# A change to a kernel

A Trainium2 kernel in Tile. Each change is traced through the code before it is run; then its result is given, and at the end why.

## The inputs

The reference program's inputs, by name, type and shape:

~~~text
L0_attn_x: float32 [2, 2048, 256]
L0_attn_lambdas: float32 [6, 1, 1, 256]
L0_attn_k_A: float32 [256, 64]
L0_attn_k_B: float32 [64, 256]
L0_attn_g_A: float32 [256, 128]
L0_attn_g_B: float32 [128, 256]
L0_attn_w_A: float32 [256, 64]
L0_attn_w_B: float32 [64, 256]
L0_attn_w_miu: float32 [1, 1, 256]
L0_attn_a_A: float32 [256, 64]
L0_attn_a_B: float32 [64, 256]
L0_attn_a_time: float32 [1, 1, 256]
L0_attn_x_A: float32 [256, 192]
L0_attn_x_B: float32 [6, 32, 256]
L0_attn_x_miu: float32 [1, 1, 256]
L0_attn_x_time: float32 [4, 64]
L0_attn_gn_gamma: float32 [256]
L0_attn_gn_beta: float32 [256]
L0_attn_rW: float32 [256, 256]
L0_attn_kW: float32 [256, 256]
L0_attn_vW: float32 [256, 256]
L0_attn_oW: float32 [256, 256]
L0_ffn_wi: float32 [1024, 256]
L0_ffn_bi: float32 [1024]
L0_ffn_wo: float32 [256, 1024]
L0_ffn_bo: float32 [256]
L0_ffn_lora_A: float32 [8, 16, 256]
L0_ffn_lora_B: float32 [8, 1024, 16]
L0_ffn_gate_w: float32 [8, 256]
L0_ffn_gate_b: float32 [8]
~~~

## The kernel

This version passes the check below. Parts that the changes do not touch are left out, as marked.

~~~python
import math
from contextlib import ExitStack
import concourse.bass as bass
import concourse.tile as tile
from concourse import mybir
from concourse.masks import make_identity
from concourse._compat import with_exitstack
F32 = mybir.dt.float32
U8 = mybir.dt.uint8
AF = mybir.ActivationFunctionType
ALU = mybir.AluOpType
AX = mybir.AxisListType
P = 128
# ... lines 14 to 25 stand in the diff
def timemix_gated_by_lora_experts(ctx: ExitStack, tc: tile.TileContext, a: dict, out: bass.AP):
    nc = tc.nc
    PS = bass.MemoryType.PSUM
    const = ctx.enter_context(tc.tile_pool(name="const", bufs=1))
    wp = ctx.enter_context(tc.tile_pool(name="weights", bufs=1))
    hold = ctx.enter_context(tc.tile_pool(name="hold", bufs=1))
    sb2 = ctx.enter_context(tc.tile_pool(name="sb2", bufs=2))
# ... lines 33 to 54 stand in the diff
    nc.sync.dma_start(out=cvec, in_=a["cvec"].rearrange("(m p) j -> p m j", p=P))
    gateb = const.tile([P, E], F32, name="gateb")
    nc.sync.dma_start(out=gateb, in_=a["gate_b"].partition_broadcast(P))
    def weight(name, rows=P):
        src = a[name]
        k, n = src.shape[0] // rows, src.shape[1]
        t = wp.tile([rows, k, n], F32, name=f"w_{name}")
        nc.sync.dma_start(out=t, in_=src.rearrange("(k p) n -> p k n", p=rows))
        return t
    gwT = weight("gateT")
    xA = weight("x_A")
    xB = weight("x_B", 96)
    rWT = weight("rWT")
    wkA = weight("wkA")
    wkB = weight("wkB")
    kWT = weight("kWT")
    load_x(1)
    aA = weight("a_A")
    aB = weight("a_B", 64)
    vWT = weight("vWT")
    gA = weight("g_A")
    gB = weight("g_B")
    oWT = weight("oWT")
    lAT = weight("lAT")
    lBT = weight("lBT")
    wiT = weight("wiT")
    woT = weight("woT")
    biT = const.tile([P, DFF // P], F32, name="biT")
    nc.sync.dma_start(out=biT, in_=a["bi"].rearrange("(k p) -> p k", p=P), allow_slow_non_contiguous=True)
    gamma = const.tile([P, C], F32, name="gamma")
    nc.sync.dma_start(out=gamma, in_=a["gn_gamma"].partition_broadcast(P))
    beta = const.tile([P, C], F32, name="beta")
    nc.sync.dma_start(out=beta, in_=a["gn_beta"].partition_broadcast(P))
    bo2 = const.tile([P, C], F32, name="bo2")
    nc.sync.dma_start(out=bo2, in_=a["bo"].partition_broadcast(P))
# ... lines 90 to 116 stand in the diff
        d = len(ap.shape)
        if d == 2:
            return ap.rearrange("p (n w h) -> p n w h", w=2, h=h)[:, :, which, :]
        return ap.rearrange("p m (n w h) -> p m n w h", w=2, h=h)[:, :, :, which, :]
    xtsel = const.tile([P, 2, H], F32, name="xtsel")
    nc.gpsimd.memset(xtsel, 0.0)
    for c in range(2):
        for par in range(2):
            rows = slice(64 * par, 64 * par + 64)
            nc.vector.tensor_copy(xtsel[rows, c, 2 * c + par : 2 * c + par + 1],
                                  cvec[rows, c, CV["x_time"] : CV["x_time"] + 1])
# ... lines 128 to 150 stand in the diff
        st = sb1.tile([P, NK, 6], F32, tag="bst", name=f"bst{i}")
        mv = sb1.tile([P, NK, 2], F32, tag="bmv", name=f"bmv{i}")
        for k in range(NK):
            nc.vector.bn_stats(st[:, k, :], xt[:, k, :])
            nc.vector.bn_aggr(mv[:, k, :], st[:, k, :])
        rstd = sb1.tile([P, NK], F32, tag="rstd", name=f"rstd{i}")
        nc.vector.tensor_scalar(rstd, mv[:, :, 1], LN_EPS, None, ALU.add)
        nc.scalar.activation(rstd, rstd, AF.Sqrt)
        nc.vector.reciprocal(rstd, rstd)
        xn = t512("ta", f"xn{i}", 4)
        for k in range(NK):
            nc.vector.tensor_scalar(xn[:, k, :], xt[:, k, :], mv[:, k, 0:1], rstd[:, k : k + 1],
                                    ALU.subtract, ALU.mult)
        yield
        xTp = psf(f"xTp{i}").rearrange("p (c t) -> p c t", c=2)
# ... lines 166 to 181 stand in the diff
                                           ALU.mult, ALU.add)
        yield
        lgp = psf(f"lgp{i}")[:, : NK * E].rearrange("p (k e) -> p k e", e=E)
        for k in range(NK):
            for c in range(2):
                nc.tensor.matmul(lgp[:, k, :], xT[:, c, k * P : (k + 1) * P], gwT[:, c, :],
                                 start=(c == 0), stop=(c == 1))
        lg = sb1.tile([P, NK, E], F32, tag="lg", name=f"lg{i}")
        nc.vector.tensor_tensor(lg, lgp, gateb.unsqueeze(1).broadcast_to([P, NK, E]), ALU.add)
        yield
        mixp = psf(f"mixp{i}").rearrange("p (m t) -> p m t", m=2)
        for m in range(2):
            for c in range(2):
                nc.tensor.matmul(mixp[:96, m, :], xA[:, c, m * 96 : (m + 1) * 96], xm[:, c, :],
                                 start=(c == 0), stop=(c == 1))
        mix = sb1.tile([96, 2, SUP], F32, tag="mix", name=f"mix{i}")
        nc.scalar.activation(mix, mixp[:96], AF.Tanh)
        mx = sb1.tile([P, NK], F32, tag="mx", name=f"mx{i}")
        nc.vector.tensor_reduce(mx, lg, AX.X, ALU.max)
        for k in range(NK):
            nc.vector.tensor_scalar(lg[:, k, :], lg[:, k, :], mx[:, k : k + 1], LOG_TINY,
                                    ALU.subtract, ALU.max)
        ex = sb1.tile([P, NK, E], F32, tag="ex", name=f"ex{i}")
        nc.scalar.activation(ex, lg, AF.Exp)
        yield
        gt = sb1.tile([P, NK, E, E], F32, tag="gt", name=f"gt{i}")
        ge = sb1.tile([P, NK, E, E], F32, tag="ge", name=f"ge{i}")
        other = lg.unsqueeze(2).broadcast_to([P, NK, E, E])
        own = lg.unsqueeze(3).broadcast_to([P, NK, E, E])
        nc.vector.tensor_tensor(gt, other, own, ALU.is_gt)
        nc.vector.tensor_tensor(ge, other, own, ALU.is_ge)
        nc.vector.tensor_tensor(ge, ge, lower.unsqueeze(1).broadcast_to([P, NK, E, E]), ALU.mult)
        nc.vector.tensor_tensor(gt, gt, ge, ALU.max)
        rank = sb1.tile([P, NK, E], F32, tag="rank", name=f"rank{i}")
        nc.vector.tensor_reduce(rank, gt, AX.X, ALU.add)
        oh = q["oh"] = sb2.tile([P, NK, 2, E], F32, tag="oh", name=f"oh{i}")
        for s in range(2):
            nc.vector.tensor_scalar(oh[:, :, s, :], rank, float(s), None, ALU.is_equal)
        den = sb1.tile([P, NK], F32, tag="den", name=f"den{i}")
        nc.vector.tensor_reduce(den, ex, AX.X, ALU.add)
        nc.vector.reciprocal(den, den)
        nc.vector.scalar_tensor_tensor(ex, rank, 2.0, ex, ALU.is_lt, ALU.mult)
        vsum = q["vsum"] = sb2.tile([P, NK], F32, tag="vsum", name=f"vsum{i}")
        nc.vector.tensor_reduce(vsum, ex, AX.X, ALU.add)
        nc.vector.tensor_tensor(vsum, vsum, den, ALU.mult)
        yield
        def mixed(g):
            r0, m = 32 * (g % 3), g // 3
            mp = psf(f"miu{i}_{g}").rearrange("p (c t) -> p c t", c=2)
            for c in range(2):
                nc.tensor.matmul(mp[:, c, :], xB[r0 : r0 + 32, m, c * P : (c + 1) * P],
                                 mix[r0 : r0 + 32, m, :], start=True, stop=True)
            xd = t512("ta", f"xd{i}_{g}", 4)
            for c in range(2):
                nc.vector.scalar_tensor_tensor(xd[:, c, :], mp[:, c, :], cv("lam", c, g), dx[:, c, :],
                                               ALU.add, ALU.mult)
            nc.gpsimd.tensor_add(xd, xd, xT)
            return xd
        def project(w, src, name, extra=None):
            p = psf(name).rearrange("p (c t) -> p c t", c=2)
# ... lines 242 to 249 left out
        AR = q["AR"] = sb2.tile([P, 2, 516], F32, tag="AR", name=f"AR{i}", bufs=3)
        BK = q["BK"] = sb2.tile([P, 2, 2 * SUP], F32, tag="BK", name=f"BK{i}", bufs=3)
        rv = AR[:, 1, 1:513].rearrange("p (c t) -> p c t", c=2)
        av = AR[:, 0, 0:512].rearrange("p (c t) -> p c t", c=2)
        bv = BK[:, 0, :].rearrange("p (c t) -> p c t", c=2)
        kv = BK[:, 1, :].rearrange("p (c t) -> p c t", c=2)
# ... lines 256 to 259 left out
        wkp = psf(f"wkp{i}")[:, :SUP]
# ... lines 261 to 264 left out
        wk = sb1.tile([P, SUP], F32, tag="wk", name=f"wk{i}")
# ... lines 266 to 270 left out
        kraw = sb1.tile([P, 2, SUP], F32, tag="kraw", name=f"kraw{i}")
        nc.scalar.copy(kraw, kp)
        ksq = t512("ta", f"ksq{i}", 4)
        nc.gpsimd.tensor_mul(ksq, kraw, kraw)
        yield
        nc.scalar.copy(rv, project(rWT, xr, f"rp{i}"))
        yield
        zp = psf(f"zp{i}").rearrange("p (c t) -> p c t", c=2)
        for co in range(2):
            nc.tensor.matmul(zp[:, co, :], wkB[0:64, 0, co * P : (co + 1) * P], wk[0:64, :], start=True, stop=True)
        dec = q["dec"] = sb2.tile([P, 2 * SUP], F32, tag="dec", name=f"dec{i}")
        dec3 = dec.rearrange("p (c t) -> p c t", c=2)
        for co in range(2):
            nc.scalar.activation(dec3[:, co, :], zp[:, co, :], AF.Sigmoid, bias=cv("w_miu", co))
        nc.vector.tensor_scalar(dec, dec, 2.0**-114, math.exp(-0.5), ALU.max, ALU.mult)
        yield
        ssp = psf(f"ssp{i}")[:, :SUP]
        for c in range(2):
            nc.tensor.matmul(ssp, ones, ksq[:, c, :], start=(c == 0), stop=(c == 1))
        rn = sb1.tile([P, SUP], F32, tag="rn", name=f"rn{i}")
        nc.vector.tensor_scalar(rn, ssp, 1e-24, None, ALU.max)
        nc.vector.reciprocal(rn, rn)
        yield
        xa = mixed(4)
        yield
        aap = psf(f"aap{i}")[:64, :SUP]
        for c in range(2):
            nc.tensor.matmul(aap, aA[:, c, :], xa[:, c, :], start=(c == 0), stop=(c == 1))
        aa = sb1.tile([64, SUP], F32, tag="aa", name=f"aa{i}")
        nc.scalar.copy(aa, aap)
        yield
        xg = mixed(5)
        yield
        agp = psf(f"agp{i}").rearrange("p (c t) -> p c t", c=2)
        for co in range(2):
            nc.tensor.matmul(agp[:, co, :], aB[:, 0, co * P : (co + 1) * P], aa, start=True, stop=True)
        ag = sb1.tile([P, 2, SUP], F32, tag="ag", name=f"ag{i}")
        for co in range(2):
            nc.scalar.activation(ag[:, co, :], agp[:, co, :], AF.Sigmoid, bias=cv("a_time", co))
        yield
        ggp = psf(f"ggp{i}")[:, :SUP]
        for c in range(2):
            nc.tensor.matmul(ggp, gA[:, c, :], xg[:, c, :], start=(c == 0), stop=(c == 1))
        gg = q["gg"] = sb2.tile([P, SUP], F32, tag="gg", name=f"gg{i}", bufs=3)
        nc.scalar.activation(gg, ggp, AF.Tanh)
        yield
        xv = mixed(3)
        yield
        vp = psf(f"vp{i}").rearrange("p (k c) -> p k c", k=NK)
        for k in range(NK):
            for c in range(2):
                nc.tensor.matmul(vp[:, k, :], xv[:, c, k * P : (k + 1) * P], vWT[:, c, :],
                                 start=(c == 0), stop=(c == 1))
        V = q["V"] = sb2.tile([P, NK, C], F32, tag="V", name=f"V{i}", bufs=3)
        nc.scalar.copy(V, vp)
        nc.scalar.activation(rn, rn, AF.Sqrt)
        sq = t512("ta", f"sq{i}", 4)
        nc.scalar.activation(sq, dec3, AF.Sqrt)
        yield
        kn = t512("ta", f"kn{i}", 4)
        nc.gpsimd.tensor_mul(kn, kraw, rn.unsqueeze(1).broadcast_to([P, 2, SUP]))
        nc.scalar.mul(av, kn, -1.0)
        nc.vector.scalar_tensor_tensor(bv, ag, 2.0, kn, ALU.mult, ALU.mult)
# ... lines 334 to 344 stand in the diff
            for c in range(2):
                nc.tensor.matmul(bop[:, k, :], rk[:, c, k * P : (k + 1) * P], xtsel[:, c, :],
                                 start=(c == 0), stop=(c == 1))
        bon = q["bon"] = sb2.tile([P, NK * H], F32, tag="bon", name=f"bon{i}", bufs=3)
        nc.vector.tensor_copy(bon, bop.rearrange("p k h -> p (k h)"))
        yield
# ... lines 351 to 381 stand in the diff
            first = bpv[:, :, 0:1].unsqueeze(1).broadcast_to([P, 2, np_, h])
            second = bpv[:, :, 1:2].unsqueeze(1).broadcast_to([P, 2, np_, h])
            qa = runs(AR[:, :, 0 : 2 * SUP], h, 1)
# ... lines 385 to 513 stand in the diff
            return t.rearrange("p k (h j) -> p (k h) j", j=HS)
        def per_head(t):
            return t.unsqueeze(2).broadcast_to([P, KH, HS])
        gmean = sb1.tile([P, KH], F32, tag="gmean", name=f"gmean{i}")
        nc.vector.tensor_reduce(gmean, heads(Y), AX.X, ALU.add)
        nc.vector.tensor_scalar(gmean, gmean, 1.0 / HS, None, ALU.mult)
        nc.vector.tensor_tensor(heads(Y), heads(Y), per_head(gmean), ALU.subtract)
        ysq = t512("tc", f"ysq{i}")
        nc.scalar.activation(ysq, Y, AF.Square)
        yield
        gvar = sb1.tile([P, KH], F32, tag="gvar", name=f"gvar{i}")
        nc.vector.tensor_reduce(gvar, heads(ysq), AX.X, ALU.add)
        nc.vector.tensor_scalar(gvar, gvar, 1.0 / HS, GN_EPS, ALU.mult, ALU.add)
        nc.scalar.activation(gvar, gvar, AF.Sqrt)
        nc.vector.reciprocal(gvar, gvar)
        nc.vector.tensor_tensor(heads(Y), heads(Y), per_head(gvar), ALU.mult)
        nc.gpsimd.tensor_mul(Y, Y, gamma.unsqueeze(1).broadcast_to([P, NK, C]))
        nc.gpsimd.tensor_add(Y, Y, beta.unsqueeze(1).broadcast_to([P, NK, C]))
        bonv = t512("tc", f"bonv{i}")
        nc.gpsimd.tensor_mul(heads(bonv), heads(V), per_head(q["bon"]))
        nc.gpsimd.tensor_add(Y, Y, bonv)
        yield
        yield
        gp = psf(f"gp{i}").rearrange("p (k c) -> p k c", k=NK)
        for k in range(NK):
            nc.tensor.matmul(gp[:, k, :], q["gg"][:, k * P : (k + 1) * P], gB[:, 0, :], start=True, stop=True)
        nc.vector.tensor_tensor(Y, Y, gp, ALU.mult)
        yield
        ygp = psf(f"ygp{i}").rearrange("p (c t) -> p c t", c=2)
        for c in range(2):
            for k in range(NK):
                nc.tensor.transpose(ygp[:, c, k * P : (k + 1) * P], Y[:, k, c * P : (c + 1) * P], ident)
        yg = t512("tc", f"yg{i}")
        nc.scalar.copy(yg, ygp)
        yield
        op = psf(f"op{i}").rearrange("p (k c) -> p k c", k=NK)
        for k in range(NK):
            for c in range(2):
                nc.tensor.matmul(op[:, k, :], yg[:, c, k * P : (k + 1) * P], oWT[:, c, :],
                                 start=(c == 0), stop=(c == 1))
# ... lines 554 to 560 stand in the diff
        q = data[i]
        xT, oh, vsum = q["xT"], q["oh"], q["vsum"]
        lap = psf(f"lap{i}")[:, : NK * P].rearrange("p (k r) -> p k r", k=NK)
        for k in range(NK):
            for c in range(2):
                nc.tensor.matmul(lap[:, k, :], xT[:, c, k * P : (k + 1) * P], lAT[:, c, :],
                                 start=(c == 0), stop=(c == 1))
        la = t512("tf", f"la{i}").rearrange("p k (s r) -> p k s r", s=2)
        for k in range(NK):
            for s in range(2):
                nc.vector.tensor_tensor(
                    la[:, k, s, :].rearrange("p (e r) -> p e r", r=R),
                    lap[:, k, :].rearrange("p (e r) -> p e r", r=R),
                    oh[:, k, s, :].unsqueeze(2).broadcast_to([P, E, R]), ALU.mult)
        yield
        latp = psf(f"latp{i}").rearrange("p (s t) -> p s t", s=2)
        for s in range(2):
            for k in range(NK):
                nc.tensor.transpose(latp[:, s, k * P : (k + 1) * P], la[:, k, s, :], ident)
        lat = t512("tf", f"lat{i}")
        nc.scalar.copy(lat, latp)
        yield
        hT = sb1.tile([P, DFF // P, SUP], F32, tag="hT", name=f"hT{i}")
        for f in range(DFF // P):
            fc = slice(f * P, (f + 1) * P)
            basep = psf(f"basep{i}_{f}")[:, :SUP]
            for c in range(2):
                nc.tensor.matmul(basep, wiT[:, c, fc], xT[:, c, :], start=(c == 0), stop=(c == 1))
            base = sb2.tile([P, SUP], F32, tag="base", name=f"base{i}_{f}")
            nc.scalar.activation(base, basep, AF.Identity, bias=biT[:, f : f + 1])
            yield
            lop = psf(f"lop{i}_{f}").rearrange("p (s t) -> p s t", s=2)
            nc.tensor.matmul(lop, lBT[:, 0, fc], lat, start=True, stop=True)
            hs = sb2.tile([P, 2, SUP], F32, tag="hs", name=f"hs{i}_{f}")
            nc.vector.tensor_tensor(hs, lop, base.unsqueeze(1).broadcast_to([P, 2, SUP]), ALU.add)
            nc.scalar.activation(hs, hs, AF.Relu)
            nc.gpsimd.tensor_add(hT[:, f, :], hs[:, 0, :], hs[:, 1, :])
            yield
        gate = q["gate"] = t512("gate", f"gate{i}")
        for k in range(NK):
            fop = psf(f"fop{i}_{k}")[:, :C]
            for f in range(DFF // P):
                nc.tensor.matmul(fop, hT[:, f, k * P : (k + 1) * P], woT[:, f, :],
                                 start=(f == 0), stop=(f == DFF // P - 1))
            nc.vector.tensor_tensor(gate[:, k, :], fop, bo2, ALU.add)
            yield
        sg = t512("tf", f"sg{i}")
        for k in range(NK):
            nc.scalar.activation(sg[:, k, :], gate[:, k, :], AF.Sigmoid, scale=vsum[:, k : k + 1])
# ... lines 610 to 619 stand in the diff
            if next(part[2], part) is part:
                live.remove(part)
def kernel(**inputs):
    import numpy as np
    import concourse.bacc as bacc
    from concourse.bass_utils import run_bass_kernel_spmd
    g = {k[3:]: np.asarray(v) for k, v in inputs.items()}
    at = {k[5:]: v for k, v in g.items() if k.startswith("attn_")}
    ff = {k[4:]: v for k, v in g.items() if k.startswith("ffn_")}
    flat = {
        "x": at["x"].reshape(B * T, C),
        "cvec": np.stack([*at["lambdas"].reshape(6, C), at["x_miu"].reshape(C), at["w_miu"].reshape(C),
                          at["a_time"].reshape(C), at["x_time"].reshape(C)], axis=1),
        "x_A": at["x_A"],
        "x_B": at["x_B"].reshape(192, C),
        "rWT": at["rW"].T, "kWT": at["kW"].T, "vWT": at["vW"].T, "oWT": at["oW"].T,
        "wkA": np.concatenate([at["w_A"], at["k_A"]], axis=1),
        "wkB": np.concatenate([at["w_B"], at["k_B"]], axis=0),
        "a_A": at["a_A"], "a_B": at["a_B"], "g_A": at["g_A"], "g_B": at["g_B"],
        "gn_gamma": at["gn_gamma"], "gn_beta": at["gn_beta"],
        "gateT": ff["gate_w"].T, "gate_b": ff["gate_b"],
        "lAT": ff["lora_A"].reshape(E * R, C).T,
        "lBT": ff["lora_B"].transpose(0, 2, 1).reshape(E * R, DFF),
        "wiT": ff["wi"].T, "bi": ff["bi"], "woT": ff["wo"].T, "bo": ff["bo"],
    }
    nc = bacc.Bacc("TRN2", target_bir_lowering=False, num_devices=1)
    arrays, args = {}, {}
    for name, v in flat.items():
        v = np.ascontiguousarray(v)
        arrays[f"in_{name}"] = v
        args[name] = nc.dram_tensor(f"in_{name}", v.shape, mybir.dt.from_np(v.dtype), kind="ExternalInput").ap()
    out = nc.dram_tensor("out_0", (B, T, C), F32, kind="ExternalOutput").ap()
    with tile.TileContext(nc) as tc:
        timemix_gated_by_lora_experts(tc, args, out)
    r = run_bass_kernel_spmd(nc, [arrays], core_ids=[0])
    return r.results[0]["out_0"]
~~~

## The check

Each version is built for the chip and then run in the instruction-level simulator with its race detector on. The run must end, and the outputs must be finite and agree with the reference within bounds. A version can fail by a data race, a semaphore race, a deadlock, NaN or inf, wrong values, a read of memory that it has not written, or a refusal by the build. The simulator fills memory that was never written with NaN and refuses most reads of bytes that still belong to an earlier tile. Tile gives a tile its slot at its first write; tiles of one tag take their slots in the order in which the code first writes them, while other ready work may be reordered; a deadlock over slots is found when the kernel is built.

## Change 1, to the kernel above

~~~diff
--- before.py
+++ after.py
@@ -14,12 +14,15 @@
 B, T, C = 2, 2048, 256
 H, HS = 4, 64
 DFF, E, R = 1024, 8, 16
+L = 64
 SUP = 256
-NK = SUP // P
-LEVELS = [1, 2, 4, 8, 16, 32, 64]
+NK = SUP // (B * L)
+NCH = SUP // L
+LEVELS = [1, 2, 4, 8, 16, 32]
+LMAX = LEVELS[-1]
 LN_EPS = 1e-5
 GN_EPS = 1e-5 * H
-DW = 132
+DW = 66
 LOG_TINY = -87.3365
 CV = {"lam": 0, "x_miu": 6, "w_miu": 7, "a_time": 8, "x_time": 9}
 @with_exitstack
@@ -33,22 +36,23 @@
     sb1 = ctx.enter_context(tc.tile_pool(name="sb1", bufs=1))
     ps_f = ctx.enter_context(tc.tile_pool(name="ps_f", bufs=2, space=PS))
     ps_lev = ctx.enter_context(tc.tile_pool(name="ps_lev", bufs=2, space=PS))
-    ps_inv = ctx.enter_context(tc.tile_pool(name="ps_inv", bufs=2, space=PS))
-    ps_ch = ctx.enter_context(tc.tile_pool(name="ps_ch", bufs=2, space=PS))
+    ps_inv = ctx.enter_context(tc.tile_pool(name="ps_inv", bufs=1, space=PS))
+    ps_ch = ctx.enter_context(tc.tile_pool(name="ps_ch", bufs=1, space=PS))
     def psf(name):
         return ps_f.tile([P, 512], F32, tag="f", name=name)
     def t512(tag, name, bufs=None):
         return sb2.tile([P, 2, SUP], F32, tag=tag, name=name, bufs=bufs)
-    xin = a["x"].rearrange("(b n k p) c -> b n p k c", b=B, k=NK, p=P)
-    xout = out.rearrange("b (n k p) c -> b n p k c", k=NK, p=P)
-    NSUP = T // SUP
-    blocks = [(b, n) for n in range(NSUP) for b in range(B)]
+    xin = a["x"].rearrange("(b n k p) c -> b n p k c", b=B, k=NK, p=L)
+    xout = out.rearrange("b (n k p) c -> b n p k c", k=NK, p=L)
+    NBLK = B * T // SUP
     xs_t = {}
+    def half(b):
+        return slice(L * b, L * b + L)
     def load_x(i):
-        if i < len(blocks) and i not in xs_t:
-            b, n = blocks[i]
+        if i < NBLK and i not in xs_t:
             t = sb2.tile([P, NK, C], F32, tag="x", name=f"x{i}", bufs=4)
-            nc.sync.dma_start(out=t, in_=xin[b, n])
+            for b in range(B):
+                nc.sync.dma_start(out=t[half(b)], in_=xin[b, i])
             xs_t[i] = t
     load_x(0)
     cvec = const.tile([P, 2, 10], F32, name="cvec")
@@ -90,27 +94,31 @@
     nc.vector.tensor_scalar(bo2, bo2, 2.0, None, ALU.mult)
     ident = const.tile([P, P], F32, name="ident")
     make_identity(nc, ident)
+    eye = const.tile([P, L], F32, name="eye")
+    for b in range(B):
+        nc.vector.tensor_copy(eye[half(b)], ident[half(b), half(b)])
     ones = const.tile([P, P], F32, name="ones")
     nc.gpsimd.memset(ones, 1.0)
     lower = const.tile([P, E, E], F32, name="lower")
     nc.gpsimd.memset(lower, 1.0)
     nc.gpsimd.affine_select(out=lower, in_=lower, compare_op=ALU.is_gt, fill=0.0, base=0,
                             pattern=[[1, E], [-1, E]], channel_multiplier=0)
-    mask = const.tile([P, len(LEVELS), 64], U8, name="mask")
-    maskT = const.tile([P, len(LEVELS), 64], U8, name="maskT")
+    mask = const.tile([P, len(LEVELS), LMAX], U8, name="mask")
+    maskT = const.tile([P, len(LEVELS), LMAX], U8, name="maskT")
     for m, second in ((mask, 0), (maskT, 1)):
-        mf = t512("ta", f"mf{second}", 4).rearrange("p a t -> p (a t)")[:, : len(LEVELS) * 64]
+        mf = t512("ta", f"mf{second}", 4).rearrange("p a t -> p (a t)")[:, : len(LEVELS) * LMAX]
         nc.gpsimd.memset(mf, 1.0)
         for li, h in enumerate(LEVELS):
-            n, lo = 64 // h, second * h
-            mv = mf[:, li * 64 : (li + 1) * 64].rearrange("p (n h) -> p n h", h=h)
-            nc.gpsimd.affine_select(out=mv, in_=mv, compare_op=ALU.is_ge, fill=0.0, base=-lo,
-                                    pattern=[[-2 * h, n], [0, h]], channel_multiplier=1)
-            nc.gpsimd.affine_select(out=mv, in_=mv, compare_op=ALU.is_ge, fill=0.0, base=lo + h - 1,
-                                    pattern=[[2 * h, n], [0, h]], channel_multiplier=-1)
-        nc.vector.tensor_copy(m, mf.rearrange("p (l c) -> p l c", c=64))
+            n, lo = LMAX // h, second * h
+            for b in range(B):
+                mv = mf[half(b), li * LMAX : (li + 1) * LMAX].rearrange("p (n h) -> p n h", h=h)
+                nc.gpsimd.affine_select(out=mv, in_=mv, compare_op=ALU.is_ge, fill=0.0, base=-lo,
+                                        pattern=[[-2 * h, n], [0, h]], channel_multiplier=1)
+                nc.gpsimd.affine_select(out=mv, in_=mv, compare_op=ALU.is_ge, fill=0.0, base=lo + h - 1,
+                                        pattern=[[2 * h, n], [0, h]], channel_multiplier=-1)
+        nc.vector.tensor_copy(m, mf.rearrange("p (l c) -> p l c", c=LMAX))
     def mask_of(m, li, h, k):
-        n = 64 // h
+        n = LMAX // h
         v = m[:, li, :].rearrange("p (n h) -> p n h", h=h)
         return v.unsqueeze(1).broadcast_to([P, k, n, h])
     def runs(ap, h, which):
@@ -128,23 +136,21 @@
     def cv(name, c, j=0):
         k = CV[name] + j
         return cvec[:, c, k : k + 1]
-    Dbuf = [hold.tile([P, 2, 8, DW], F32, name=f"D{j}") for j in range(4)]
-    M1buf = [hold.tile([P, 4, P], F32, name=f"M1_{j}") for j in range(2)]
-    RLbuf = [hold.tile([P, 2 * NK, 2], F32, name=f"RL{j}") for j in range(3)]
-    STbuf = [[hold.tile([P, 2, P], F32, name=f"ST{b}_{j}") for j in range(2)] for b in range(B)]
-    for t in Dbuf + M1buf + RLbuf + STbuf[0] + STbuf[1]:
+    Dbuf = [hold.tile([P, 2, 8 * NK, DW], F32, name=f"D{j}") for j in range(2)]
+    M1buf = [hold.tile([P, NK, H, L], F32, name=f"M1_{j}") for j in range(2)]
+    STbuf = [hold.tile([P, 2, B, L], F32, name=f"ST_{j}") for j in range(2)]
+    for t in Dbuf + M1buf + STbuf:
         nc.gpsimd.memset(t, 0.0)
-    xT_last = {}
+    first = hold.tile([P, 2, NCH, L], F32, name="first")
+    nc.gpsimd.memset(first, 0.0)
+    xT_last = [first]
     data = {}
-    state = [0] * B
-    count = {"D": 0, "M1": 0}
+    state = [0]
+    count = {"M1": 0}
     def take(bufs, kind):
         count[kind] += 1
         return bufs[count[kind] % len(bufs)]
-    def head_cols(pair, par):
-        return slice(pair * P + par * 64, pair * P + par * 64 + 64)
     def front(i):
-        b, n = blocks[i]
         q = data[i] = {}
         load_x(i + 1)
         xt = q["x"] = xs_t.pop(i)
@@ -166,16 +172,17 @@
         for c in range(2):
             for k in range(NK):
                 nc.tensor.transpose(xTp[:, c, k * P : (k + 1) * P], xn[:, k, c * P : (c + 1) * P], ident)
-        xTb = sb2.tile([P, 2, SUP + 1], F32, tag="xT", name=f"xT{i}", bufs=3)
-        if n == 0:
-            nc.vector.memset(xTb[:, :, 0:1], 0.0)
-        else:
-            nc.vector.tensor_copy(xTb[:, :, 0:1], xT_last[b][:, :, SUP : SUP + 1])
-        nc.scalar.copy(xTb[:, :, 1:], xTp)
-        xT_last[b] = xTb
-        xT = q["xT"] = xTb[:, :, 1:]
+        xT = q["xT"] = sb2.tile([P, 2, SUP], F32, tag="xT", name=f"xT{i}", bufs=3)
+        nc.scalar.copy(xT, xTp)
         dx = sb1.tile([P, 2, SUP], F32, tag="dx", name=f"dx{i}")
-        nc.gpsimd.tensor_sub(dx, xTb[:, :, 0:SUP], xT)
+        xj = xT.rearrange("p c (j t) -> p c j t", t=L)
+        dj = dx.rearrange("p c (j t) -> p c j t", t=L)
+        xm_, dm = xT.rearrange("p c (j t) -> p (c j) t", t=L), dx.rearrange("p c (j t) -> p (c j) t", t=L)
+        nc.gpsimd.tensor_sub(dm[:, :, 1:], xm_[:, :, 0 : L - 1], xm_[:, :, 1:])
+        nc.gpsimd.tensor_sub(dj[:, :, B:, 0:1], xj[:, :, 0 : NCH - B, L - 1 : L], xj[:, :, B:, 0:1])
+        before = xT_last[0]
+        nc.gpsimd.tensor_sub(dj[:, :, 0:B, 0:1], before[:, :, NCH - B :, L - 1 : L], xj[:, :, 0:B, 0:1])
+        xT_last[0] = xj
         xm = t512("ta", f"xm{i}", 4)
         for c in range(2):
             nc.vector.scalar_tensor_tensor(xm[:, c, :], dx[:, c, :], cv("x_miu", c), xT[:, c, :],
@@ -334,11 +341,6 @@
         nc.gpsimd.tensor_mul(kv, kn, sq)
         rk = t512("ta", f"rk{i}", 4)
         nc.gpsimd.tensor_mul(rk, kn, rv)
-        RL = q["RL"] = RLbuf[i % len(RLbuf)]
-        lastr = q["lastr"] = AR[:, 1, 1:513].rearrange("p (m t) -> p m t", t=P)[:, :, P - 1 : P]
-        for par in range(2):
-            rows = slice(64 * par, 64 * par + 64)
-            nc.vector.tensor_copy(RL[rows, :, par : par + 1], lastr[rows])
         yield
         bop = psf(f"bop{i}")[:, : NK * H].rearrange("p (k h) -> p k h", h=H)
         for k in range(NK):
@@ -351,31 +353,42 @@
     def levels(i):
         q = data[i]
         AR, BK = q["AR"], q["BK"]
-        Ds, Xs, Zs = [], [], []
-        for k in range(NK):
-            Ds.append(take(Dbuf, "D"))
-            Xs.append(sb2.tile([P, 4, P], F32, tag="X", name=f"X{i}_{k}", bufs=2))
-            Zs.append(sb2.tile([P, 4, P], F32, tag="Z", name=f"Z{i}_{k}", bufs=4))
-            for t in (Xs[k], Zs[k]):
-                nc.gpsimd.tensor_copy(t, ident.unsqueeze(1).broadcast_to([P, 4, P]))
-        q["D"], q["Z"] = Ds, Zs
+        D = q["D"] = Dbuf[i % 2]
+        X = sb1.tile([P, NK, H, L], F32, tag="X", name=f"X{i}")
+        Z = q["Z"] = sb2.tile([P, NK, H, L], F32, tag="Z", name=f"Z{i}")
+        nc.gpsimd.tensor_copy(X.rearrange("p k e t -> p (k e) t"),
+                              eye.unsqueeze(1).broadcast_to([P, NK * H, L]))
         bp = q["dec"]
-        def products(li, h, k):
-            D = Ds[k]
-            levp = [ps_lev.tile([P, 2, 2, P], F32, tag="lev", name=f"lev{i}_{k}_{h}_{par}") for par in range(2)]
-            for pair in range(2):
-                c0 = pair * SUP + k * P
-                for key in range(2):
-                    for par in range(2):
-                        rows = slice(64 * par, 64 * par + 64)
-                        nc.tensor.matmul(
-                            levp[par][:, pair, key, :].rearrange("p (q n h) -> p q n h", q=2, h=h),
-                            BK[rows, key, c0 : c0 + P], runs(AR[rows, :, c0 : c0 + P], h, 1),
-                            start=True, stop=True)
+        def products(li, h):
+            levp = [ps_lev.tile([P, 8 * NK, LMAX], F32, tag="lev", name=f"lev{i}_{h}_{par}") for par in range(2)]
+            out_ = [t.rearrange("p (m q) (n h) -> p m q n h", q=2, h=h) for t in levp]
+            for k in range(NK):
+                for pair in range(2):
+                    for key in range(2):
+                        for b in range(B):
+                            for par in range(2):
+                                rows, c0 = half(par), ((pair * NK + k) * B + b) * L
+                                nc.tensor.matmul(out_[par][half(b), (k * 2 + pair) * 2 + key],
+                                                 BK[rows, key, c0 : c0 + L],
+                                                 runs(AR[rows, :, c0 : c0 + L], h, 1), start=True, stop=True)
             for par in range(2):
                 nc.vector.copy_predicated(
-                    runs(D[:, par, :, 0:P], h, 1), mask_of(mask, li, h, 8),
-                    levp[par].rearrange("p a b (q n h) -> p (a b q) n h", q=2, h=h))
+                    runs(D[:, par, :, 0:L], h, 1), mask_of(mask, li, h, 8 * NK),
+                    levp[par].rearrange("p m (n h) -> p m n h", h=h))
+        def last_queries():
+            lp = [ps_lev.tile([P, 4 * NK, 1], F32, tag="lev", name=f"last{i}_{par}") for par in range(2)]
+            for k in range(NK):
+                for pair in range(2):
+                    for key in range(2):
+                        for b in range(B):
+                            for par in range(2):
+                                rows, c0 = half(par), ((pair * NK + k) * B + b) * L
+                                nc.tensor.matmul(lp[par][half(b), (k * 2 + pair) * 2 + key, :],
+                                                 BK[rows, key, c0 : c0 + L], AR[rows, 1, c0 + L : c0 + L + 1],
+                                                 start=True, stop=True)
+            for par in range(2):
+                nc.vector.tensor_copy(
+                    D[:, par].rearrange("p (m q) v -> p m q v", q=2)[:, :, 1, L : L + 1], lp[par])
         def decay_on(h, bp):
             np_ = SUP // h
             bpv = bp.rearrange("p (n w) -> p n w", w=2)
@@ -385,129 +398,155 @@
             nc.vector.tensor_tensor(qa, qa, first, ALU.mult)
             ka = runs(BK, h, 0)
             nc.gpsimd.tensor_mul(ka, ka, second)
-            nbp = sb2.tile([P, np_], F32, tag=f"bp{2 * h}", name=f"bp{i}_{2 * h}", bufs=3 if h == 64 else 1)
+            nbp = sb2.tile([P, np_], F32, tag=f"bp{2 * h}", name=f"bp{i}_{2 * h}", bufs=3 if h == LMAX else 1)
             nc.gpsimd.tensor_mul(nbp, bpv[:, :, 0], bpv[:, :, 1])
             return nbp
+        def each():
+            for e in range(H):
+                for k in range(NK):
+                    for b in range(B):
+                        yield e, k, b
+        def Nt(e, k, b):
+            return D[half(b), e % 2, (k * 2 + e // 2) * 4, 0:L]
+        def inv_tile(name):
+            t = ps_inv.tile([P, NK, 512], F32, tag="inv", name=name)
+            return t[:, :, 0 : H * LMAX], t[:, :, H * LMAX : 2 * H * LMAX], t[:, :, 0 : H * L]
+        def by_head(t, h):
+            return t.rearrange("p k (e n h) -> p k e n h", e=H, h=h)
+        def flat(t, h, which):
+            return runs(t.rearrange("p k e t -> p (k e) t"), h, which)
+        def first_inverse():
+            m1 = by_head(inv_tile(f"n{i}")[0], 1)
+            for e, k, b in each():
+                nc.tensor.matmul(m1[half(b), k, e], Nt(e, k, b), runs(eye[half(b)], 1, 0), start=True, stop=True)
+            nc.vector.copy_predicated(flat(X, 1, 0).rearrange("p (k e) n h -> p k e (n h)", k=NK),
+                                      maskT[:, 0, :].unsqueeze(1).unsqueeze(1).broadcast_to([P, NK, H, LMAX]),
+                                      m1.rearrange("p k e n h -> p k e (n h)"))
+        def first_transpose():
+            zp = inv_tile(f"zt{i}")[2].rearrange("p k (e t) -> p k e t", t=L)
+            for e, k, b in each():
+                nc.tensor.matmul(zp[half(b ^ k), k, e], X[half(b), k, e, :], eye[half(b)], start=True, stop=True)
+            nc.scalar.copy(Z, zp)
         M1s = {}
-        def inverse1(li, h, k):
-            D, X, Z = Ds[k], Xs[k], Zs[k]
-            Nt = [D[:, par, 4 * pair, 0:P] for par in range(2) for pair in range(2)]
-            m1p = ps_inv.tile([P, 4, 64], F32, tag="inv", name=f"m1p{i}_{k}_{h}")
-            for hd in range(4):
-                nc.tensor.matmul(m1p[:, hd, :].rearrange("p (n h) -> p n h", h=h), Nt[hd],
-                                 runs(ident if h == 1 else X[:, hd, :], h, 0), start=True, stop=True)
-            m1v = m1p.rearrange("p m (n h) -> p m n h", h=h)
-            if h == 1:
-                nc.vector.copy_predicated(runs(X, h, 0), mask_of(maskT, li, h, 4), m1v)
-                Nall = D.rearrange("p a (b m) v -> p (a b) m v", m=4)[:, :, 0, 0:P]
-                nc.vector.copy_predicated(runs(Z, h, 1), mask_of(mask, li, h, 4), runs(Nall, h, 1))
-            else:
-                M1s[k] = take(M1buf, "M1")
-                nc.scalar.copy(runs(M1s[k], h, 0), m1v)
-        def inverse2(li, h, k):
-            M1, X, Z = M1s[k], Xs[k], Zs[k]
-            xz = ps_inv.tile([P, 2, 4, 64], F32, tag="inv", name=f"xz{i}_{k}_{h}")
-            for hd in range(4):
-                if h < 64:
-                    nc.tensor.matmul(xz[:, 0, hd, :].rearrange("p (n h) -> p n h", h=h), Z[:, hd, :],
-                                     runs(M1[:, hd, :], h, 0), start=True, stop=True)
-                nc.tensor.matmul(xz[:, 1, hd, :].rearrange("p (n h) -> p n h", h=h), M1[:, hd, :],
-                                 runs(Z[:, hd, :], h, 1), start=True, stop=True)
-            if h < 64:
-                nc.vector.copy_predicated(runs(X, h, 0), mask_of(maskT, li, h, 4),
-                                          xz[:, 0].rearrange("p m (n h) -> p m n h", h=h))
-            nc.vector.copy_predicated(runs(Z, h, 1), mask_of(mask, li, h, 4),
-                                      xz[:, 1].rearrange("p m (n h) -> p m n h", h=h))
+        def inverse1(li, h):
+            m1 = inv_tile(f"m1p{i}_{h}")[0]
+            m1h = by_head(m1, h)
+            for e, k, b in each():
+                nc.tensor.matmul(m1h[half(b ^ k), k, e], Nt(e, k, b), runs(X[half(b), k, e, :], h, 0),
+                                 start=True, stop=True)
+            M1 = M1s[0] = take(M1buf, "M1")
+            for k in range(NK):
+                nc.scalar.copy(runs(M1[:, k], h, 0), m1h[:, k])
+        def inverse2(li, h):
+            M1 = M1s[0]
+            xp, zp, _ = inv_tile(f"xz{i}_{h}")
+            xh, zh = by_head(xp, h), by_head(zp, h)
+            if h < LMAX:
+                for e, k, b in each():
+                    nc.tensor.matmul(xh[half(b), k, e], Z[half(b ^ k), k, e, :], runs(M1[half(b ^ k), k, e, :], h, 0),
+                                     start=True, stop=True)
+            for k in range(NK):
+                for e in range(H):
+                    for b in range(B):
+                        nc.tensor.matmul(zh[half(b), k, e], M1[half(b), k, e, :], runs(Z[half(b), k, e, :], h, 1),
+                                         start=True, stop=True)
+            for k in range(NK):
+                if h < LMAX:
+                    nc.vector.copy_predicated(runs(X[:, k], h, 0), mask_of(maskT, li, h, H), xh[:, k])
+                nc.vector.copy_predicated(runs(Z[:, k], h, 1), mask_of(mask, li, h, H), zh[:, k])
         todo = [None] + list(enumerate(LEVELS)) + [None]
         for now, before in zip(todo[1:], todo[:-1]):
             if now:
-                products(*now, 0)
-                yield
-                products(*now, 1)
+                products(*now)
                 bp = decay_on(now[1], bp)
-                if now[1] == 64:
-                    q["bp"] = bp
-                    nc.vector.tensor_tensor(q["lastr"], q["lastr"], bp.unsqueeze(2), ALU.mult)
                 yield
             if before:
-                for k in range(NK):
-                    inverse1(*before, k)
+                if before[1] == 1:
+                    first_inverse()
                     yield
-                if before[1] > 1:
-                    for k in range(NK):
-                        inverse2(*before, k)
-                        yield
+                    first_transpose()
+                    yield
+                else:
+                    inverse1(*before)
+                    yield
+                    inverse2(*before)
+                    yield
+        q["bp"] = bp
+        last_queries()
+        lastr = AR[:, 1, 1:513].rearrange("p (m t) -> p m t", t=L)[:, :, L - 1 : L]
+        nc.vector.tensor_tensor(lastr, lastr, bp.unsqueeze(2), ALU.mult)
+        yield
     def chunks(i):
-        b, n = blocks[i]
         q = data[i]
-        AR, BK, RL, V, bp, xt = q["AR"], q["BK"], q["RL"], q["V"], q["bp"], q["x"]
+        AR, BK, V, xt = q["AR"], q["BK"], q["V"], q["x"]
+        D, Z = q["D"], q["Z"]
+        bpk = q["bp"].rearrange("p (a k b) -> p a k b", a=2, k=NK)
         Y = sb1.tile([P, NK, C], F32, tag="Y", name=f"Y{i}")
-        for k in range(NK):
-            D, Z = q["D"][k], q["Z"][k]
-            D6 = D.rearrange("p a (b y q) v -> p a b y q v", b=2, y=2)
-            S = STbuf[b][state[b] % 2]
-            Sn = STbuf[b][(state[b] + 1) % 2]
-            state[b] += 1
-            chp = ps_ch.tile([P, 512], F32, tag="ch", name=f"rhsp{i}_{k}")
-            for pair in range(2):
-                c0 = pair * SUP + k * P
-                for key in range(2):
-                    j = 256 + (pair * 2 + key) * 2
-                    nc.tensor.matmul(chp[:, j : j + 2], BK[:, key, c0 : c0 + P], RL[:, pair * NK + k, :],
-                                     start=True, stop=True)
-                nc.tensor.matmul(chp[:, pair * P : (pair + 1) * P], AR[:, 0, c0 : c0 + P], S[:, pair, :],
-                                 start=True, stop=False)
+        def of_head(ap, e):
+            return ap[:, e * L : (e + 1) * L]
+        def pair_matrix(k, b, par, pair, key, query):
+            return D[half(b), par, ((k * 2 + pair) * 2 + key) * 2 + query, query : query + L]
+        def ch_tile(name):
+            return ps_ch.tile([P, 2, 512], F32, tag="ch", name=name)[:, :, 0:P].rearrange("p z (a j) -> p z a j", a=2)
+        for k in range(NK):
+            S = STbuf[state[0] % 2]
+            Sn = STbuf[(state[0] + 1) % 2]
+            state[0] += 1
+            Sd = sb1.tile([P, 2, B, L], F32, tag="Sd", name=f"Sd{i}_{k}")
+            nc.gpsimd.tensor_mul(Sd, S, bpk[:, :, k, :].unsqueeze(3).broadcast_to([P, 2, B, L]))
+            def carried(dst, query, flip):
                 for par in range(2):
-                    nc.tensor.matmul(chp[:, head_cols(pair, par)], D6[:, par, pair, 1, 0, 0:P],
-                                     V[:, k, head_cols(pair, par)], start=False, stop=(par == 1))
-            rhs = sb1.tile([P, C], F32, tag="rhs", name=f"rhs{i}_{k}")
-            nc.scalar.copy(rhs, chp[:, :C])
+                    for pair in range(2):
+                        for b in range(B):
+                            c0 = ((pair * NK + k) * B + b) * L + query
+                            nc.tensor.matmul(dst[half(b ^ flip), par, pair, :], AR[half(par), query, c0 : c0 + L],
+                                             S[half(par), pair, b, :], start=False, stop=True, skip_group_check=True)
+            rp = ch_tile(f"rhsp{i}_{k}")
             for par in range(2):
-                nc.vector.tensor_copy(
-                    D6[:, par, :, :, 1, P : P + 1],
-                    chp[:, 256:264].rearrange("p (a y r) -> p a y r", a=2, y=2)[:, :, :, par : par + 1])
+                for pair in range(2):
+                    for b in range(B):
+                        nc.tensor.matmul(rp[half(b ^ k), par, pair, :], pair_matrix(k, b, par, pair, 1, 0),
+                                         of_head(V[half(b), k, :], 2 * pair + par),
+                                         start=(pair == 0), stop=False, skip_group_check=True)
+            carried(rp, 0, k)
+            rhs = sb1.tile([P, 2, 2, L], F32, tag="rhs", name=f"rhs{i}_{k}")
+            nc.scalar.copy(rhs, rp)
             yield
             BTp = psf(f"BTp{i}_{k}").rearrange("p (a y s) -> p a y s", a=2, y=2)
             for pair in range(2):
-                c0 = pair * SUP + k * P
+                c0 = (pair * NK + k) * B * L
                 for key in range(2):
                     nc.tensor.transpose(BTp[:, pair, key, :], BK[:, key, c0 : c0 + P], ident)
             BT = sb1.tile([P, 2, 2, P], F32, tag="BT", name=f"BT{i}_{k}")
             nc.scalar.copy(BT, BTp)
             yield
-            up = ps_ch.tile([P, 512], F32, tag="ch", name=f"up{i}_{k}")
+            up = ps_ch.tile([P, 2, 512], F32, tag="ch", name=f"up{i}_{k}")[:, 0, 0:C]
+            for e in range(H):
+                for b in range(B):
+                    nc.tensor.matmul(of_head(up[half(b)], e), Z[half(b ^ k), k, e, :], rhs[half(b ^ k), e % 2, e // 2, :],
+                                     start=True, stop=True)
+            U = sb1.tile([P, C], F32, tag="U", name=f"U{i}_{k}")
+            nc.scalar.copy(U, up)
+            yield
+            sp = ch_tile(f"sp{i}_{k}")
             for pair in range(2):
-                for par in range(2):
-                    nc.tensor.matmul(up[:, head_cols(pair, par)], Z[:, 2 * par + pair, :],
-                                     rhs[:, head_cols(pair, par)], start=True, stop=True)
-            U = sb1.tile([P, C], F32, tag="U", name=f"U{i}_{k}")
-            nc.scalar.copy(U, up[:, :C])
-            yield
-            sp = ps_ch.tile([P, 512], F32, tag="ch", name=f"sp{i}_{k}")
-            for pair in range(2):
-                pc = slice(pair * P, (pair + 1) * P)
-                nc.tensor.matmul(sp[:, pc], BT[:, pair, 1, :], V[:, k, pc], start=True, stop=False)
-                nc.tensor.matmul(sp[:, pc], BT[:, pair, 0, :], U[:, pc], start=False, stop=True)
-            for pair in range(2):
-                for par in range(2):
-                    rows = slice(64 * par, 64 * par + 64)
-                    m = pair * NK + k
-                    nc.vector.scalar_tensor_tensor(
-                        Sn[rows, pair, par * 64 : par * 64 + 64], S[rows, pair, par * 64 : par * 64 + 64],
-                        bp[rows, m : m + 1], sp[rows, head_cols(pair, par)], ALU.mult, ALU.add)
-            yield
-            yp = ps_ch.tile([P, 512], F32, tag="ch", name=f"yp{i}_{k}")
-            for pair in range(2):
-                c0 = pair * SUP + k * P
-                nc.tensor.matmul(yp[:, pair * P : (pair + 1) * P], AR[:, 1, 1 + c0 : 1 + c0 + P], S[:, pair, :],
-                                 start=True, stop=False)
-                for par in range(2):
-                    hc = head_cols(pair, par)
-                    nc.tensor.matmul(yp[:, hc], D6[:, par, pair, 1, 1, 1 : P + 1], V[:, k, hc],
-                                     start=False, stop=False)
-                    nc.tensor.matmul(yp[:, hc], D6[:, par, pair, 0, 1, 1 : P + 1], U[:, hc],
-                                     start=False, stop=(par == 1))
-            nc.scalar.copy(Y[:, k, :], yp[:, :C])
+                for key, val in ((1, V[:, k, :]), (0, U)):
+                    for par in range(2):
+                        for b in range(B):
+                            nc.tensor.matmul(sp[half(par), b, pair, :], BT[half(b), pair, key, half(par)],
+                                             of_head(val[half(b)], 2 * pair + par), start=(key == 1), stop=(key == 0))
+            nc.vector.tensor_tensor(Sn.rearrange("p a b j -> p b a j"), sp, Sd.rearrange("p a b j -> p b a j"), ALU.add)
+            yield
+            yp = ch_tile(f"yp{i}_{k}")
+            for par in range(2):
+                for pair in range(2):
+                    for key, val in ((1, V[:, k, :]), (0, U)):
+                        for b in range(B):
+                            nc.tensor.matmul(yp[half(b), par, pair, :], pair_matrix(k, b, par, pair, key, 1),
+                                             of_head(val[half(b)], 2 * pair + par),
+                                             start=(pair == 0 and key == 1), stop=False, skip_group_check=True)
+            carried(yp, 1, 0)
+            nc.scalar.copy(Y[:, k, :].rearrange("p (a z j) -> p z a j", a=2, z=2), yp)
             yield
         KH = NK * H
         def heads(t):
@@ -554,7 +593,8 @@
         gate = q["gate"]
         nc.vector.tensor_tensor(gate, op, gate, ALU.mult)
         nc.gpsimd.tensor_add(xt, xt, gate)
-        nc.sync.dma_start(out=xout[b, n], in_=xt)
+        for b in range(B):
+            nc.sync.dma_start(out=xout[b, i], in_=xt[half(b)])
         del data[i]
         yield
     def experts(i):
@@ -610,10 +650,10 @@
             nc.vector.scalar_tensor_tensor(gate[:, k, :], gate[:, k, :], vsum[:, k : k + 1], sg[:, k, :],
                                            ALU.mult, ALU.mult)
         yield
-    steps = {front: 22, levels: 36, chunks: 16, experts: 22}
-    for i in range(-1, len(blocks) + 1):
+    steps = {front: 22, levels: 19, chunks: 16, experts: 22}
+    for i in range(-1, NBLK + 1):
         live = [[0.0, 1.0 / steps[f], f(j)] for f, j in ((chunks, i - 1), (levels, i), (experts, i), (front, i + 1))
-                if 0 <= j < len(blocks)]
+                if 0 <= j < NBLK]
         while live:
             part = min(live, key=lambda s: s[0])
             part[0] += part[1]
~~~

### Trace

1. Hunks in order.
- Constants: L=64, NK=2, NCH=4, LMAX=32, DW=66.
- Pools: ps_inv and ps_ch go to bufs=1; load_x makes two 64-partition DMAs.
- eye, mask, maskT are built per half.
- Dbuf is two tiles [P,2,16,66]; M1buf [P,2,4,64]; STbuf [P,2,2,64]; new `first`.
- front: xT loses the extra column; three GpSimd subtractions make dx.
- RL is removed.
- levels: new products, last_queries, first_inverse, first_transpose, inverse1, inverse2; Z loses its identity copy.
- chunks: Sd, carried, rp, up, sp, yp on 64-partition tiles.
- Store per half; schedule counts.

2. PSUM space. ps_f takes 2 banks. A lev tile [P,16,32] is 2048 B, one bank, so 2 banks. inv [P,2,512] and ch [P,2,512] take 2 banks each. The total is 8 of 8. The lp tiles share tag "lev" and need two slots at once; bufs=2 supplies them. SBUF cannot be totalled from the printed lines; Dbuf stays at 2×8448 = 4×4224 B, and X, Z shrink.

3. Token shift. Column order per c is (k, b, t), so chunk j = 2k+b. `dj[:, :, B:, 0:1]` takes the last token of chunk j-2, the same batch one k earlier. Chunks 0,1 take chunks 2,3 of `before`, the zeroed `first` at i=0. All of dx is written. xT has bufs=3, so block i-1's tile is still held while front(i) writes its own.

4. Row-tile collisions. The Trainium skill, PSUM — Partial Sum Buffer, states that TensorE writes from different row tiles of one tiling mode into one bank and quadrant collide, while different quadrants are independent. Row tile is the start partition of the operands.
- products: row half par goes to levp[par], separate tiles.
- first_inverse: bank k, output half b, row b.
- first_transpose and inverse1: bank k, output half b^k, row b; one row per half.
- inverse2: xh writes bank k, half b, from row b^k; zh writes bank k, half b, from row b. For k=1 these differ. Is there separation? The last xh into bank 1, half 0 is (e=3,k=1,b=0), followed by (3,1,1), then eight zh matmuls for k=0 into bank 0 before zh reaches bank 1. No semaphore lies between them; matmuls complete in program order, but that alone is not stated to exclude overlap. This stays open as a possible conflict.
- rp, yp: bank par, first from row b, then `carried` from row par. For bank 0, half 0 at k=0, rows 0 then 0; half 1, row 1 then row 0, with the four par=1 matmuls (eight for yp) between; bank 1, half 0 has row 0 then row 1 with the four par=0 carried matmuls between. Same open point.
- up, sp: one row per bank and half.

5. Accumulation flags. In rp, `start=(pair == 0)` clears the bits of bank par on output half b^k; pair 1 finds clear bits and overwrites; `carried` then adds. yp follows the same idiom: pair 0 key 1 starts, key 0 adds, pair 1 key 1 overwrites, key 0 adds. In sp, pair 1's start clears bank b, half par, after pair 0's group has finished, and data is kept. The two halves are distinct quadrants.

6. D indexing. Slot is ((k*2+pair)*2+key)*2+q, at most 15. products writes levp rows m=(k*2+pair)*2+key, q, which flatten to the same slot. `Nt` uses (k*2+e//2)*4, key 0, q 0, with par=e%2; head e=2*pair+par matches `of_head`. `pair_matrix` with query 1 reads columns 1..64, within DW=66. D was zeroed by memset, so unmasked entries are written.

7. last_queries timing. The removed code copied lastr into RL before any decay and multiplied it with BK in chunks, after all levels. The new code runs after the loop, reading `AR[rows, 1, c0 + L]`, the r of the chunk's last token. Has decay_on altered that column? `qa = runs(AR[:, :, 0 : 2 * SUP], h, 1)` scales storage columns in second halves. Column c0+L is position 0 of the next chunk, a first half at every h, or column 512, outside the range. It is unscaled, and `lastr` is scaled only afterwards, a write Tile orders after the read. BK is fully decayed. The result lands in D column L for q=1. The final scaling with bp, [P,8] after h=32, matches eight chunks and `bpk` (a k b). AR[:,1,0] is never written, and nothing reads it.

8. Is the lp matmul legal? The moving operand is one fp32 column and the output a single column, at 4-byte offsets 0..28. Element alignment holds. The removed version used two columns; the Trainium skill does not say that one is refused. A builder limit remains a risk.

9. Z and its partitions. first_inverse computes Nt.T on even columns and masks with maskT into X, which starts as eye. first_transpose computes X.T@eye into zp[half(b^k), k, e], all 4×64 columns of both banks, and `nc.scalar.copy(Z, zp)` writes all of Z before any read. It equals identity plus masked N, as the removed code built. Z of (k,b) lives at half b^k. inverse1 puts m1 at half b^k, and M1 is copied there. xh reads Z and M1 at b^k and writes half b, X's place. zh uses M1 and Z at the same half and writes that half. Masks are built per half with local partitions, assuming affine_select counts channels from the operand's start; the Trainium skill does not say. If counted absolutely, half 1 masks would be empty and values wrong.

10. M1 stale parts. `runs(M1[:, k], h, 0)` rewrites first-half columns only; other columns hold zeros or older levels. In zh they are output rows; `mask` (second=0) keeps rows in first halves, which are fresh. In xh only fresh columns are read, and unwanted blocks fall outside maskT or meet zeros of block-diagonal Z.

11. chunks data flow. rhs sits at half b^k with layout (par, pair); `rhs[half(b ^ k), e % 2, e // 2, :]` matches, and U lands at half b. BT rows are tokens (b,t), columns half(par). Sn = sp + S·bp in (b, a, j) order on both sides. Y columns are (pair, par, j), the head order. Access patterns stay within three free dimensions on VectorE after the rearranges.

12. Slots. ch with bufs=1 is used rp, up, sp, yp, each evacuated before the next. Z has two slots for levels(i) and chunks(i-1); Dbuf[i%2] alternates likewise. X is read only in levels. Sd is freed at the sp add. No cycle appears.

13. Forecast. No certain fault was found. Possible ones, in order met: a build refusal of the one-column matmul or of SBUF space, the channel base of affine_select, and the row-tile overlap in inverse2, rp, yp. The riskiest access is zh into bank 1; the k-outer loop `for k in range(NK): for e in range(H)` places eight bank-0 matmuls in front of it. A pass is the likeliest result.

Verdict before the run: it passes the check (chance of passing: 60 in 100).

### Result

The version failed with a data race.

~~~text
PsumBankConflict: PSUM bank conflict (core 0): PE WRITE(xz0_2_717) and the earlier PE WRITE(xz0_2_717) both use PSUM bank 5, partitions 0-31, and nothing orders them: the earlier instruction is PE instruction #252 and engine PE is only synchronized with PE instructions through #228. PSUM collision: two Tensor Engine matmuls from different row tiles (stationary operands at SBUF partitions 64 and 0, tiling mode 64x64) write the same PSUM bank quadrant (partitions 0-63 and 0-63) without ordering. The PE array runs different row tiles of one tiling mode concurrently; on trn2 this is NRT error 1004 (PSUM_COLLISION) at 4 or more fp32 columns per matmul and silently wrong sums at 1-2 columns.
Prior Instruction I-732 :  PE Matmult out=[dt.float32@xz0_2_717_set+608:[[1024, 64], [1, 32]]] in=[dt.float32@M1_1_213_set+33216:[[512, 64], [4, 16], [1, 2]], dt.float32@Z0_411_set+33216:[[512, 64], [1, 64]]] start_tensor_calc=True stop_tensor_calc=True tile_size=(64, 64) tile_position=(64, 0) 
Current Instruction I-742 :  PE Matmult out=[dt.float32@xz0_2_717_set+640:[[1024, 64], [1, 32]]] in=[dt.float32@Z0_411_set+258:[[512, 64], [4, 16], [1, 2]], dt.float32@M1_1_213_set+256:[[512, 64], [1, 64]]] start_tensor_calc=True stop_tensor_calc=True tile_size=(64, 64) tile_position=(0, 0) 
~~~

## Trying a fix

Step 4 left this open. Prior I-732 (offset 608, rows 64) is `xh` at k=1, e=3, b=0; current I-742 (offset 640, rows 0) is `zh` at k=1, e=0, b=0. Row tiles need separate banks; step 4's `rp` and `yp` need evacuation before `carried`.

~~~diff
--- before.py
+++ after.py
@@ -411,5 +411,6 @@
         def inv_tile(name):
             t = ps_inv.tile([P, NK, 512], F32, tag="inv", name=name)
-            return t[:, :, 0 : H * LMAX], t[:, :, H * LMAX : 2 * H * LMAX], t[:, :, 0 : H * L]
+            zs = t[:, 0, H * LMAX : (1 + NK) * H * LMAX].rearrange("p (k f) -> p k f", k=NK)
+            return t[:, :, 0 : H * LMAX], zs, t[:, :, 0 : H * L]
         def by_head(t, h):
             return t.rearrange("p k (e n h) -> p k e n h", e=H, h=h)
@@ -501,5 +502,5 @@
                             c0 = ((pair * NK + k) * B + b) * L + query
                             nc.tensor.matmul(dst[half(b ^ flip), par, pair, :], AR[half(par), query, c0 : c0 + L],
-                                             S[half(par), pair, b, :], start=False, stop=True, skip_group_check=True)
+                                             S[half(par), pair, b, :], start=True, stop=True)
             rp = ch_tile(f"rhsp{i}_{k}")
             for par in range(2):
@@ -508,8 +509,10 @@
                         nc.tensor.matmul(rp[half(b ^ k), par, pair, :], pair_matrix(k, b, par, pair, 1, 0),
                                          of_head(V[half(b), k, :], 2 * pair + par),
-                                         start=(pair == 0), stop=False, skip_group_check=True)
-            carried(rp, 0, k)
+                                         start=True, stop=True)
             rhs = sb1.tile([P, 2, 2, L], F32, tag="rhs", name=f"rhs{i}_{k}")
             nc.scalar.copy(rhs, rp)
+            rc = ch_tile(f"rhsc{i}_{k}")
+            carried(rc, 0, k)
+            nc.vector.tensor_tensor(rhs, rhs, rc, ALU.add)
             yield
             BTp = psf(f"BTp{i}_{k}").rearrange("p (a y s) -> p a y s", a=2, y=2)
@@ -545,7 +548,10 @@
                             nc.tensor.matmul(yp[half(b), par, pair, :], pair_matrix(k, b, par, pair, key, 1),
                                              of_head(val[half(b)], 2 * pair + par),
-                                             start=(pair == 0 and key == 1), stop=False, skip_group_check=True)
-            carried(yp, 1, 0)
-            nc.scalar.copy(Y[:, k, :].rearrange("p (a z j) -> p z a j", a=2, z=2), yp)
+                                             start=(key == 1), stop=(key == 0))
+            Yk = Y[:, k, :].rearrange("p (a z j) -> p z a j", a=2, z=2)
+            nc.scalar.copy(Yk, yp)
+            yc = ch_tile(f"yc{i}_{k}")
+            carried(yc, 1, 0)
+            nc.vector.tensor_tensor(Yk, Yk, yc, ALU.add)
             yield
         KH = NK * H
~~~

Both `zh` blocks move to bank 0, columns 128 to 383, where every write to half b comes from row b; bank 1 keeps only `xh` of k=1. `rc` and `yc` reuse the single ch slot, so each waits for the copy out of `rp` or `yp`. PSUM stays at 8 banks, and each add reads one PSUM input. Later faults, such as mask values or the one-column matmul, may still show. Chance of passing: 77 in 100.

The patched version passed the check.

The run confirms that the patch clears the race check and keeps the values right; the patched version was not run on a chip. The patch cures the fault. It gives up adding `carried` in PSUM: those matmuls now wait for the copy out of `rp` or `yp`. No run tested the hunks for `rp` and `yp` alone. "Row tiles need separate banks" is too strict: a wait between the two row tiles is enough, and `rc` and `yc` rely on one. "Both `zh` blocks move" is false: k=0 already lay in bank 0, columns 128 to 255; only k=1 moves.

## Why change 1 failed

The Trainium skill, PSUM — Partial Sum Buffer, states that different row tiles must not access one bank at once and that software must synchronize them. Before the change these matmuls spanned all 128 partitions, one row tile, so queue order was enough. At 32 columns an overlap on a chip gives error 1004; whether nine matmuls between prevent the overlap was not run.

The trace in hindsight. Step 4 named the exact pair and wrote "No semaphore lies between them" and "This stays open as a possible conflict". Step 13 then forecast a pass because the loop "places eight bank-0 matmuls in front of it". It assumed that distance in the queue orders row tiles, which the check does not accept. The printed code showed `half(b ^ k)` and `half(b)` on one bank with no wait between them, which pointed to a failure.

The second open point of step 4, `carried` adding into `rp` and `yp`, was not reported, since the run stopped first. The patched version lacks it: `carried` writes `rc` and `yc` with `start=True` only after the copy out of `rp` or `yp`, and VectorE adds them to `rhs` and `Yk`. Step 4 undercounted those gaps by one: five for `rp`, and nine for bank 0 of `yp`.

Step 2 is false on Dbuf: the old tiles were 8448 B each, so 4×8448 falls to 2×8448.

To carry over. When a change splits matmuls into row tiles, list for every PSUM bank and 32-partition quadrant of the output the start partitions of the operands whose matmuls write it. Two different row tiles of one tiling mode on one bank and quadrant with no wait or explicit drain between them are a conflict for the race check, even with nine other matmuls between them.
